# A change to a kernel

A Trainium2 kernel in raw Bass. Each change is traced through the code before it is run; then its result is given, and at the end why.

## The inputs

From the reference program:

~~~python
kernel_name = 'mk_gnn_preln_d1_gnn_r8_5a9f36'
_drawn_inputs = setup_inputs
def setup_inputs(seed: int=0):
    np.random.seed(seed)
    _w = jnp.asarray
    def _rec_inputs():
        import jax
        import jax.numpy as jnp
        _gk = jax.random.key(seed)
        x = -0.000202 + 1 * jax.random.normal(jax.random.fold_in(_gk, 1), (6250, 64), jnp.float32)
        src = jax.random.randint(jax.random.fold_in(_gk, 2), (200000,), 0, 6250, jnp.int32)
        dst = jax.random.randint(jax.random.fold_in(_gk, 3), (200000,), 0, 6250, jnp.int32)
        _o = jnp.argsort(dst, stable=True)
        src = src[_o]
        dst = dst[_o]
        return (x, src, dst)
    x, src, dst = _rec_inputs()
    def _L0_gnn_setup():
        import jax, jax.numpy as jnp
        import numpy as np
        N_NODES = 12500
        N_EDGES = 200000
        D = 64
        def _ngcf_conv(x, W1, W2, src, dst, n_nodes):
            ones = jnp.ones(src.shape[0], dtype=x.dtype)
            deg_out = jnp.clip(jax.ops.segment_sum(ones, src, num_segments=n_nodes), 1.0)
            deg_in = jnp.clip(jax.ops.segment_sum(ones, dst, num_segments=n_nodes), 1.0)
            norm = jax.lax.rsqrt(deg_out[src] * deg_in[dst])
            h_src = x[src]
            h_dst = x[dst]
            msg = (h_src @ W1 + h_src * h_dst @ W2) * norm[:, None]
            agg = jax.ops.segment_sum(msg, dst, num_segments=n_nodes)
            return x @ W1 + agg
        key = jax.random.key(seed)
        ks = jax.random.split(key, 8)
        s = 1.0 / np.sqrt(D)
        return {'x': jax.random.normal(ks[0], (N_NODES, D), dtype=jnp.float32), 'edge_src': jax.random.randint(ks[1], (N_EDGES,), 0, N_NODES, dtype=jnp.int32), 'edge_dst': jax.random.randint(ks[2], (N_EDGES,), 0, N_NODES, dtype=jnp.int32), 'W1_1': jax.random.normal(ks[3], (D, D), dtype=jnp.float32) * s, 'W2_1': jax.random.normal(ks[4], (D, D), dtype=jnp.float32) * s, 'W1_2': jax.random.normal(ks[5], (D, D), dtype=jnp.float32) * s, 'W2_2': jax.random.normal(ks[6], (D, D), dtype=jnp.float32) * s}
    _L0_gnn_all = _L0_gnn_setup()
    _L0_gnn_in = {k: v for k, v in _L0_gnn_all.items() if k in ('W1_1', 'W2_1', 'W1_2', 'W2_2')}
    del _L0_gnn_all
    return {'x': x, 'src': src, 'dst': dst, 'L0_gnn_W1_1': _L0_gnn_in['W1_1'], 'L0_gnn_W2_1': _L0_gnn_in['W2_1'], 'L0_gnn_W1_2': _L0_gnn_in['W1_2'], 'L0_gnn_W2_2': _L0_gnn_in['W2_2']}
def setup_inputs(seed=0):
    import zlib
    import numpy as np
    out = dict(_drawn_inputs(seed))
    spreads = {}
    factors = {}
    for name, (base, spread) in spreads.items():
        noise = np.random.default_rng([zlib.crc32(name.encode()), seed]).standard_normal(out[name].shape)
        drawn = base * np.exp(spread * noise) if base else spread * noise
        out[name] = jnp.asarray(drawn.astype(out[name].dtype))
    for name, factor in factors.items():
        out[name] = (out[name] * factor).astype(out[name].dtype)
    return out
~~~

## The kernel

This version passes the check below. Parts that the changes do not touch are left out, as marked.

~~~python
from contextlib import ExitStack
import concourse.bass as bass
from concourse import mybir
from concourse.alu_op_type import AluOpType as ALU
ACT = mybir.ActivationFunctionType
DT = mybir.dt
F32, I32, U32, I16, U16, U8 = DT.float32, DT.int32, DT.uint32, DT.int16, DT.uint16, DT.uint8
BF16, E4, E5, F32R = DT.bfloat16, DT.float8e4, DT.float8e5, DT.float32r
X_AXIS = mybir.AxisListType.X
N = 6250
E = 200000
D = 64
P = 128
NT = 49
NPAD = NT * P
EPS = 1e-5
HEAD = 522
NHEAD = 3 * P
EROWS = HEAD * (NHEAD + 2)
EPAIRS = HEAD * NHEAD + 2 * P
FAR = 8191
TILES = 25
WIN = P + 1
EC = 1566
EDGE_CUTS = (0, 170, 519, 868, 1217, EC)
NB = 13
BLOCK_TILES = [[0]] + [[2 * n - 1, 2 * n] for n in range(1, NB)]
BLOCK_NODES = [[NT - 1]] + [list(range(4 * (n - 1), 4 * n)) for n in range(1, NB)]
TILE_ID = [TILES - 1] + list(range(TILES - 1))
GROUPS = [P // 2] + [P] * (TILES - 1)
NARROW = [*range(24), NT - 1]
WIDE = range(24, 48)
# ... lines 33 to 39 stand in the diff
L2_ORDER = [11, 12] + list(range(1, 11)) + [0]
PER_BANK = 10
LAG = 10
CHECK = 1563
def slot(t):
    return t if t == NT - 1 else (t & ~3) + 2 * (t & 1) + ((t >> 1) & 1)
def x2_slot(t):
    return 0 if t == NT - 1 else t + 1
def column(hi):
    if hi == NT - 1:
        return hi
    return (hi & ~15) + 4 * (hi & 3) + ((hi >> 2) & 3)
class Line:
    def __init__(self, sem):
        self.sem, self.count, self.steps, self.seen = sem, 0, [], {}
        self.fast = None
    def after(self, *marks):
        for sem, value in marks:
            if self.seen.get(sem.name, 0) < value:
                self.seen[sem.name] = value
                self.steps.append(lambda e, s=sem, v=value: e.wait_ge(s, v))
    def do(self, fn):
        self.count += 1
        self.steps.append(lambda e: fn(e).then_inc(self.sem, 1))
        return (self.sem, self.count)
    def plain(self, fn):
        self.steps.append(fn)
    def dma(self, chan, fn):
        chan.count += 16
        self.steps.append(lambda e: fn(e).then_inc(chan.sem, 16))
        return (chan.sem, chan.count)
    def begin_general(self):
        self.fast, self.steps = self.steps, []
    def run(self, e, flag, flag_mark):
        for step in self.fast:
            step(e)
        e.wait_ge(*flag_mark)
        general = e.value_load(flag, min_val=0, max_val=1)
        with e.If(general):
            for step in self.steps:
                step(e)
def alternate(*parts):
    parts = list(parts)
    while parts:
        parts = [p for p in parts if next(p, parts) is not parts]
class Chan:
    def __init__(self, sem):
        self.sem, self.count = sem, 0
def ngcf_program(nc, x, srcp, headp, dstp, pairs, w11, w21, w12, w22, out):
    ctx = ExitStack()
    sb = lambda name, shape, dt: ctx.enter_context(nc.sbuf_tensor(name, shape, dt))
    sem = lambda name: ctx.enter_context(nc.semaphore(name))
    chan = lambda name: Chan(sem(name))
    spill = nc.dram_tensor("spill", [NB - 3, P, NT * 512], U8).ap()
    keep = nc.dram_tensor("keep", [P, TILES * WIN], I16).ap()
    spill0 = nc.dram_tensor("spill0", [P, NT * P], U8).ap()
    table = [nc.dram_tensor(f"table{i}", [NPAD, D], F32).ap() for i in range(2)]
    PE, DVE, AC, PO, SP = (Line(sem("s_" + n)) for n in ("pe", "dve", "act", "pool", "sp"))
    xx = sb("xx", [P, 25 * P], F32)
    X1_at = nc.sbuf_base
    X1 = sb("X1", [P, len(NARROW) * 384 + len(WIDE) * 512], U8)
    zone_at = nc.sbuf_base
    zone = sb("zone", [P, 2 * NT * 512 + NT * 512], U8)
    code_at = nc.sbuf_base
    code = sb("code", [P, 46080], U8)
    K16 = sb("K16", [P, 4, 2 * P], I16)
    pool_at = nc.sbuf_base
    pool = sb("pool", [P, 9216 + 3 * 4096], U8)
    scratch_at = nc.sbuf_base
    scratch = sb("scratch", [P, 13312], U8)
    l2ring = sb("l2ring", [P, 2, HEAD], I32)
    elring = sb("elring", [P, 4, WIN, 2], I32)
    h1p = sb("h1p", [P, 256], F32)
    rring = sb("rring", [P, 2, WIN], I16)
    krow = sb("krow", [P, 4, WIN], I16)
    room = scratch[:, :].bitcast(I16)
    prep = scratch[:, 0:3072].bitcast(I16).rearrange("p (a b) -> p a b", b=256)
    yl, yh = (scratch[:, o:o + 4096].bitcast(U32).rearrange("p (a b) -> p a b", b=256) for o in (3072, 7168))
    mask = scratch[:, 11264:13312].bitcast(BF16).rearrange("p (a b) -> p a b", b=512)
    identb = sb("identb", [P, P], BF16)
# ... lines 120 to 151 left out
    wide0 = [over(f"wide0_{i}", at, n * P).rearrange("p (t w) -> p t w", w=P)
# ... lines 153 to 161 left out
    S = x1bytes[:, 0:4 * EC].bitcast(I32)
# ... lines 163 to 187 left out
    pk = ctx.enter_context(nc.psum_tensor("pk", [P, 512], F32))
# ... lines 189 to 214 left out
        DVE.do(lambda e, t=t: e.memset(t[0:64, 64:128], 0.0))
# ... lines 216 to 225 left out
    DVE.do(lambda e: e.tensor_scalar(nb1[:, :], g2[:, :], -1.0, 0.5, op0=ALU.mult, op1=ALU.add))
    DVE.after(m_h)
    v_head = DVE.do(lambda e: e.tensor_scalar(headf[:, :], headi[:, :], -1.0, -0.5, op0=ALU.mult, op1=ALU.add))
    v_bias = DVE.do(lambda e: e.tensor_scalar(rb[:, :], g2[:, :], 2.0, None, op0=ALU.add))
    a_beyond, t_found, a_blk, v_base = {}, [], [], []
# ... lines 231 to 233 left out
    def find_blocks():
# ... lines 235 to 240 left out
        t_found.append(m)
        AC.after(m, v_hb)
        a_blk.append(AC.do(lambda e: e.activation(blk[:, :], pk[:, 448:448 + TILES], ACT.Relu, bias=hbias[:, 0:1], scale=0.5)))
    def block_bases():
        DVE.after(a_blk[0])
        v_base.append(DVE.do(lambda e: e.tensor_scalar(base[:, :], blk[:, :], float(HEAD), HEAD / 2.0, op0=ALU.mult, op1=ALU.add)))
# ... lines 247 to 257 left out
    def count_block(s):
# ... lines 259 to 262 left out
        a_off[s] = AC.do(lambda e: e.activation(off[:, s:s + 1], acc2[:, s:s + 1], ACT.Identity,
                                                bias=base[:, s:s + 1], scale=-0.5))
# ... lines 265 to 271 left out
    def rel(s):
# ... lines 273 to 275 left out
        a_rr[s] = AC.do(lambda e: e.activation(rring[:, s % 2, :], elring[:, s % 4, :, 1], ACT.Relu,
                                               bias=rb[:, s:s + 1], scale=-1.0))
    def key_rows(s):
# ... lines 279 to 281 left out
        v_krow[s] = DVE.do(lambda e: e.scalar_tensor_tensor(krow[:, s % 4, :], rring[:, s % 2, :], -8192.0,
                                                            elring[:, s % 4, :, 0], op0=ALU.mult, op1=ALU.add))
# ... lines 284 to 290 left out
    def key_transpose(n):
        PE.after(p_ident)
        if n >= 2:
            PE.after(v_din[0 if n == 2 else n - 1], *v_total)
        for i, s in enumerate(BLOCK_TILES[n]):
            PE.after(v_krow[s])
            t_tr[s] = PE.do(lambda e, i=i, s=s: e.transpose(
                key_bank(n)[:, 64 * i:64 * i + 64].bitcast(BF16), krow[:, s % 4, 0:P].bitcast(BF16), identb[:, :]))
    def block_keys(n):
        return K16[:, n % 4, 0:sum(GROUPS[s] for s in BLOCK_TILES[n])]
    def key_store(n):
        keys = block_keys(n)
        w = keys.shape[-1]
        DVE.after(t_tr[BLOCK_TILES[n][-1]])
        if n >= 4:
            DVE.after(v_prep[n - 4])
        if n >= 1:
            DVE.after(v_mask[n - 1])
        v_key[n] = DVE.do(lambda e: e.tensor_scalar(keys, key_bank(n)[:, 0:w // 2].bitcast(I16), 16384.0, None, op0=ALU.add))
        DVE.after(v_key[n])
        if n >= 2:
            DVE.after(t_din[n - 2])
        m = mask[:, n % 2, 0:2 * w].rearrange("p (g r) -> p g r", r=2)
        bit = m[:, :, 1].bitcast(I16)
        v_bit = DVE.do(lambda e: e.tensor_single_scalar(bit, keys, 0x2000, op=ALU.bitwise_and))
        DVE.do(lambda e: e.tensor_single_scalar(m[:, :, 0], keys, 8192.0, op=ALU.is_lt))
        DVE.after(v_bit)
        v_mask[n] = DVE.do(lambda e: e.tensor_single_scalar(m[:, :, 1], bit, 8192.0, op=ALU.is_equal))
# ... lines 319 to 361 left out
    def edge_powers(i):
# ... lines 363 to 368 left out
        mr = AC.do(lambda e: e.activation(r, m, ACT.Identity, bias=hbias[:, 2:3], scale=-1.0))
        AC.do(lambda e: e.activation(y[:, 1, :], m.bitcast(F32), ACT.Copy, scale=2.0 ** 95))
        AC.after(mr)
        a_power[i] = AC.do(lambda e: e.activation(y[:, 0, :], r.bitcast(F32), ACT.Copy))
    def edge_last(i):
# ... lines 374 to 376 left out
        a_last[i] = AC.do(lambda e: e.activation(edge_words(i)[1][:, :, 8], h, ACT.Relu, bias=hbias[:, 3:4], scale=32.0))
    def edge_values(i):
# ... lines 379 to 382 left out
        v_value[i] = DVE.do(lambda e: e.scalar_tensor_tensor(value.bitcast(F32), dg, -3.0, mh.bitcast(F32), op0=ALU.add, op1=ALU.mult))
# ... lines 384 to 386 left out
        for k, sign in enumerate((-1.0, 1.0)):
            a_value[i] = AC.do(lambda e, k=k, sign=sign: e.activation(yv[:, k, :], value.bitcast(F32), ACT.Relu, scale=sign))
# ... lines 389 to 429 left out
    def inverse_steps(src, dst, t0=0, t1=NT):
# ... lines 431 to 440 left out
        m = DVE.do(lambda e: e.scalar_tensor_tensor(c, c, -0.5, s_, op0=ALU.mult, op1=ALU.mult))
        yield
        DVE.after(m)
        v_inv[0] = DVE.do(lambda e: e.scalar_tensor_tensor(d, c, 1.5, b, op0=ALU.add, op1=ALU.mult))
# ... lines 445 to 452 left out
    total = pk[:, 384:384 + NT]
    def out_histogram():
        AC.after(t_hist[len(EDGE_CUTS) - 2])
        a_hist.append(AC.do(lambda e: e.activation(hist, pb[0][0:64, 0:33], ACT.Copy, scale=16384.0)))
    def out_digits():
# ... lines 458 to 465 left out
        v_digits.append(DVE.do(lambda e: e.tensor_copy(digits, digit)))
        DVE.do(lambda e: e.tensor_reduce(chk[0:64, 17:18], hist, axis=X_AXIS, op=ALU.max))
    t_total, v_total = [], []
    def out_sums():
        PE.after(*v_digits, p_perm)
        for u in range(2):
            m = PE.do(lambda e, u=u: e.matmul(total, perm[:, 64 - 64 * u:192 - 64 * u], digits[:, u, :], start=(u == 0), stop=(u == 1)))
        t_total.append(m)
    def out_degrees():
        DVE.after(*t_total)
        m = DVE.do(lambda e: e.tensor_single_scalar(dout, total, 1.0, op=ALU.max))
        v_total.append(DVE.do(lambda e: e.tensor_reduce(chk[:, 18:19], total, axis=X_AXIS, op=ALU.add)))
# ... lines 478 to 480 left out
    def norm_mean(loaded):
# ... lines 482 to 484 left out
        return DVE.do(lambda e: e.tensor_single_scalar(mean, mean, -1.0 / D, op=ALU.mult))
    def first_means():
# ... lines 487 to 489 left out
        DVE.do(lambda e: e.tensor_single_scalar(mean[:, 0:MEAN], mean[:, 0:MEAN], -1.0 / D, op=ALU.mult))
    def tile_means(tiles):
        AC.after(m_x, p_ident)
        for t in tiles:
            junk = cut(scratch, 3072 + 256 * (t - MEAN), 256, F32)
            a_mean[t] = AC.do(lambda e, t=t, junk=junk: e.activation(junk, xrv[:, t, :], ACT.Copy, scale=-1.0 / D,
# ... lines 496 to 503 left out
    def norm_scale_a():
        DVE.after(*a_sq.values())
        root(var, DVE.do(lambda e: e.tensor_scalar(var, var, 1.0 / D, EPS, op0=ALU.mult, op1=ALU.add)))
# ... lines 507 to 510 left out
    def norm_shift():
        split = lambda t, o: t[:, 0:48].rearrange(o, a=2, b=2)
        DVE.after(*a_mean.values(), *t_found)
# ... lines 514 to 516 left out
        v_shift.append(DVE.do(lambda e: e.tensor_add(hv[:, 48], xrv[:, 48], mean[:, 48:49].to_broadcast([P, D]))))
# ... lines 518 to 527 left out
    def norm_relu(m):
        DVE.after(m)
        n = RELU
        v_h.append(DVE.do(lambda e: e.scalar_tensor_tensor(hv[:, 0:n, :], hv[:, 0:n, :], 0.0, bcast(rstd, range(n)),
                                                           op0=ALU.max, op1=ALU.mult)))
        AC.after(m)
        for q in range(n, NT):
            m = AC.do(lambda e, q=q: e.activation(hv[:, q, :], hv[:, q, :], ACT.Relu, scale=rstd[:, q:q + 1]))
        v_h.append(m)
# ... lines 537 to 539 left out
    def norm_apply(t, m, to):
        AC.after(m)
        AC.do(lambda e: e.activation(to[:, t, :], xrv[:, t, :], ACT.Relu, bias=mean[:, t:t + 1], scale=rstd[:, t:t + 1]))
# ... lines 543 to 546 left out
    def h_transpose(n):
# ... lines 548 to 560 left out
        a_xx0[n] = AC.do(lambda e: e.activation(xx[:, block_cols(n)], bank[:, 0:w], ACT.Copy))
# ... lines 562 to 564 left out
    def first_products(blocks):
# ... lines 566 to 581 left out
        q_done.append(AC.do(lambda e: e.activation(to, bank[:, 0:o], ACT.Copy)))
# ... lines 583 to 599 left out
    def split_input(m_rout):
# ... lines 601 to 611 left out
        for k in range(last + 2):
            if k < last:
# ... lines 614 to 619 left out
                a_hi[k] = AC.do(lambda e, k=k, n=n: e.activation(part(k, 0), F[k % 2](n), ACT.Copy))
            if 0 <= k - 1 < last:
# ... lines 622 to 627 left out
                else:
# ... lines 629 to 632 left out
                    a_mid[q] = AC.do(lambda e, q=q, n=n: e.activation(part(q, 1), R[q % 2](n), ACT.Copy))
# ... lines 634 to 640 left out
    v_prep, v_low, v_high, v_code, t_built, a_built = {}, {}, {}, {}, {}, {}
# ... lines 642 to 650 left out
        ts(P1, 3, 10, AND, SHL)
        yield
        m1 = ts(P2, 0x1C, 5, AND, SHL)
        yield
        ts(KK, 5, 3, SHR, AND)
        yield
        ts(QQ, 11, 0xB, SHR, AND)
        yield
        DVE.after(m1)
        m3 = DVE.do(lambda e: e.scalar_tensor_tensor(c(EL), c(P1), 16256.0, c(P2), op0=ALU.add, op1=ALU.add))
        yield
        ts(EH, 0x780, 1, AND, SHL)
        DVE.after(m3)
        m4 = ts(P2, 0x2000, 6, AND, SHR)
        yield
        DVE.after(m4)
        v_prep[n] = DVE.do(lambda e: e.scalar_tensor_tensor(c(EH), c(EH), 16256.0, c(P2), op0=ALU.add, op1=ALU.add))
    def prepare(n):
        alternate(prepare_steps(n))
    def pick(n, y, which, e_):
        w = sum(GROUPS[s] for s in BLOCK_TILES[n])
        DVE.after(v_prep[n])
        if n:
            DVE.after(v_code[BLOCK_TILES[n - 1][-1]])
        for k in range(4):
            m = DVE.do(lambda e, k=k: e.scalar_tensor_tensor(y[:, k, 0:w], which[:, 0:w], float(k), e_[:, 0:w].bitcast(BF16),
                                                             op0=ALU.is_equal, op1=ALU.mult))
        return m
    def low_values(n):
        v_low[n] = pick(n, yl, KK, EL)
    def high_values(n):
        v_high[n] = pick(n, yh, QQ, EH)
    def columns(s):
        n = 0 if s == 0 else (s + 1) // 2
        o = P * BLOCK_TILES[n].index(s)
        return n, slice(o, o + GROUPS[s]), GROUPS[s]
    def low_word_steps(s, js=range(8)):
        n, c, g = columns(s)
        lo = code_buffer(s)[0]
        if s == 0:
            DVE.after(a_last[4], a_value[4])
        elif s == 1:
            DVE.after(t_built[0])
        elif s == 2:
            DVE.after(t_hist[4])
        elif s >= 3:
            DVE.after(t_built[s - 2])
            if s == 4:
                DVE.after(t_applied[0])
        DVE.after(v_low[n])
        for j in js:
            op, k = (ALU.logical_shift_left, 5 - j) if j <= 5 else (ALU.logical_shift_right, j - 5)
            DVE.do(lambda e, j=j, op=op, k=k: e.tensor_scalar(
                lo[:, 0:g, j:32:8].rearrange("p g k -> p k g"), yl[:, :, c], k, 0x20202020, op0=op, op1=ALU.bitwise_and))
            yield
    def low_words(s, js=range(8)):
        alternate(low_word_steps(s, js))
    def high_words(s):
        n, c, g = columns(s)
        hi = code_buffer(s)[1]
        DVE.after(v_high[n])
        for j in range(4):
            op, k = (ALU.logical_shift_left, 5 - 2 * j) if j <= 2 else (ALU.logical_shift_right, 1)
            nk = 4 if j == 0 else 3
            v_code[s] = DVE.do(lambda e, j=j, op=op, k=k, nk=nk: e.tensor_scalar(
                hi[:, 0:g, j:j + 4 * nk - 3:4].rearrange("p (h g) k -> p h k g", h=2),
                yh[:, 0:nk, c].rearrange("p k (h g) -> p h k g", h=2), k, 0x60606060, op0=op, op1=ALU.bitwise_and))
    def codes(s):
        low_words(s)
        high_words(s)
    bank_use = [0]
    bank_free = {}
    t_applied, m_spill = {}, {}
    def codes_parts(s):
        steps = low_word_steps(s)
        for _ in steps:
            yield
        high_words(s)
        yield
    def a_block(n):
# ... lines 731 to 737 stand in the diff
        bank_use[0] += 1
        if b in bank_free:
            PE.after(bank_free[b])
        else:
            PE.after(*a_hist)
        for i in range(ng):
            s, g = BLOCK_TILES[n][(g0 + i) // P], (g0 + i) % P
            lo, hi = code_buffer(s)
            half, c = i // (ng // 2), NT * (i % (ng // 2))
            PE.after(v_code[s])
            f = lambda e, lo=lo, hi=hi, g=g, half=half, c=c: e.matmul(
                pbb[b][:, half, c:c + NT], lo[:, g, :].bitcast(E5), hi[:, g, :].bitcast(E5)[:, 0:NT], start=True, stop=True)
            if i == ng - 1 or g == GROUPS[s] - 1:
                t_built[s] = PE.do(f)
            else:
                PE.plain(f)
        AC.after(t_built[s])
        if n >= 2:
            AC.after(t_applied[n - 2])
        if n >= 3:
            AC.after(m_spill[n - 2])
        o = a_block(n).bitcast(U16)[:, :, g0:g0 + ng].rearrange("p h (b g) -> p b g h", b=2)
        bank_free[b] = AC.do(lambda e: e.activation(
            o, pbb[b][:, :, 0:NT * (ng // 2)].rearrange("p b (g h) -> p b g h", h=NT), ACT.Copy, scale=16384.0))
        a_built[n] = bank_free[b]
    ch_sp = [chan(f"d_sp{i}") for i in range(2)]
    def spill_block(n):
        SP.after(a_built[n])
        m_spill[n] = SP.dma(ch_sp[n % 2], lambda e: e.dma_start(spill[n - 1] if n else spill0,
                                                                a_block(n).rearrange("p h w -> p (h w)")))
    seq = [0]
    t_pair, v_pair, a_wide0 = {}, {}, []
    HI_AT = {column(hi): hi for hi in range(NT)}
    HI_OF = {slot(hi): hi for hi in range(NT)}
    a_t, v_s = {}, {}
    def widen_pair(n, p):
        g = len(PAIRS) * (n - 1) + p
        o, A = wide1[g % 3], a_block(n)[:, PAIRS[p]:PAIRS[p] + 2, :]
        ready = [a_built[n], *([t_pair[g - 3]] if g >= 3 else [])]
        if p in WIDE_BY_DVE:
            DVE.after(*ready)
            v_pair[g] = DVE.do(lambda e: e.tensor_scalar(o, A, 1.0 / 512, None, op0=ALU.mult))
        else:
            AC.after(*ready)
            v_pair[g] = AC.do(lambda e: e.activation(o, A, ACT.Copy, scale=1.0 / 512))
    def widen_first():
# ... lines 784 to 790 stand in the diff
        seq[0] += 1
        bank = acc[k % 2]
        w = P * len(BLOCK_NODES[n])
        A8 = a_block(n).bitcast(E4)
        last = len(NARROW) - 1
        def main(i):
            t = NARROW[i]
            if i == 0:
                PE.after(a_built[n])
                if k >= 2:
                    PE.after(v_s[k - 2])
                else:
                    PE.after(*a_xx0.values(), *q_done)
            PE.after(v_x1[t])
            f = lambda e: e.matmul(bank[:, 0:w], X1v[:, i, 0:128], A8[:, column(HI_OF[t]), 0:w], start=(i == 0), stop=(i == last))
            if i == last:
                t_applied[n] = PE.do(f)
            else:
                PE.plain(f)
        def low(i, half, a=0, b=w):
            PE.plain(lambda e: e.matmul(bank[64 * half:64 * half + 64, a:b], X1v[:, i, 128:192], A8[:, column(HI_OF[NARROW[i]]), a:b],
                                        start=False, stop=False, skip_group_check=True))
        def mains(i):
            main(i)
            main(i + 1)
        def lows(a, b):
            for i in range(a, b - 1, 2):
                low(i, 0)
                low(i + 1, 1)
            if (b - a) % 2:
                low(b - 1, 0, 0, w // 2)
# ... lines 822 to 828 stand in the diff
                PE.after(v_x1[t])
                t_pair[g] = PE.do(lambda e, t=t, moving=moving: e.matmul(bank[:, 0:w], X1f[:, t - WIDE[0], :], moving,
                                                                         start=False, stop=False))
        def end(a):
            PE.after(v_x1[NARROW[last]])
            lows(a, last + 1)
            main(last)
        steps, done, low_done, pairs = [], 0, 0, 0
        for kind in FIRST_PLAN if n == 0 else PLAN:
            if kind == "M":
                steps.append((lambda i=done: mains(i), False))
                done += 2
            elif kind == "L":
                steps.append((lambda a=low_done, b=done: lows(a, b), False))
                low_done = done
            elif kind == "P":
                steps.append((lambda p=pairs: pair(p), False))
                pairs += 1
            elif kind == "E":
                steps.append((lambda a=low_done: end(a), False))
            else:
                steps[-1] = (steps[-1][0], True)
        return k, steps
    v_v, t_lin, v_hp, a_h1, a_xx, t_h1t, v_out, m_out = {}, {}, {}, {}, {}, {}, {}, {}
    ch_o = [chan(f"d_o{i}") for i in range(2)]
    ch_r = [chan(f"d_r{i}") for i in range(2)]
    m_res = {}
    def lin_copy(k, n, layer):
        bank, w, down = acc[k % 2], P * len(BLOCK_NODES[n]), slice(64, 128)
        AC.after(t_applied[n + 100 * layer])
        if k >= 1:
            AC.after(v_s[k - 1])
        a_t[k] = AC.do(lambda e: e.activation(T[down, 0:w], bank[down, 0:w], ACT.Copy))
    def lin_sum_steps(k, n, layer):
        bank, uv = acc[k % 2], UV[k % 2]
        up, down = slice(0, 64), slice(64, 128)
        parts = [(up, down, slice(0, 256)), (down, up, slice(256, 512))] if n else [(down, up, slice(0, P))]
        DVE.after(a_t[k])
        if k >= 2:
            DVE.after(t_lin[k - 2])
        for s_, _, c in parts:
            v_s[k] = DVE.do(lambda e, s_=s_, c=c: e.tensor_add(uv[s_, c], bank[up, c], T[down, c]))
        yield
        DVE.after(v_s[k], a_xx[n] if layer else a_xx0[n])
        for s_, v_, c in parts:
            v_v[k] = DVE.do(lambda e, s_=s_, v_=v_, c=c: e.tensor_mul(uv[v_, c], uv[s_, c], xx[s_, block_cols(n)]))
    def lin_a(k, n, layer):
        lin_copy(k, n, layer)
        alternate(lin_sum_steps(k, n, layer))
    def lin_b(k, n, layer):
        PE.after(v_v[k], m_w, v_wq)
        if k >= 1:
            PE.after(v_hp[k - 1])
        else:
            PE.after(q_done[-2], q_done[-1])
        if layer:
            PE.after(a_xx[L1_ORDER[-1]])
        x0 = block_cols(n).start
        for i in range(len(BLOCK_NODES[n])):
            w = (WA if n and i < 2 else WB)[layer]
            m = PE.do(lambda e, i=i, w=w: e.matmul(pq[:, 64 * i:64 * i + 64], UV[k % 2][:, P * i:P * i + P], w[:, :],
                                                  start=True, stop=True))
        if not layer:
            t_lin[k] = m
        elif n:
            for i in range(2):
                t_lin[k] = PE.do(lambda e, i=i: e.matmul(pq[:, 256 + P * i:256 + P * i + P], xx[:, x0 + P * i:x0 + P * i + P],
                                                         WQ[layer][:, :], start=True, stop=True))
        else:
            t_lin[k] = PE.do(lambda e: e.matmul(pq[:, 256:256 + D], xx[:, x0:x0 + P], WQ[layer][:, D:2 * D], start=True, stop=True))
    def lin_c_steps(k, n, layer):
        tiles = BLOCK_NODES[n]
        nt = len(tiles)
        v3 = lambda t: t[:, 0:D * nt].rearrange("p (t d) -> p t d", d=D)
        DVE.after(t_lin[k], v_rin[n])
        if not layer:
            DVE.after(a_q[n])
        if prev_split[0]:
            DVE.after(prev_split[0])
        m = DVE.do(lambda e: e.scalar_tensor_tensor(v3(tmp), v3(pq[:, 0:256]), 1.0 if layer else 512.0, bcast(rin, tiles), op0=ALU.mult, op1=ALU.mult))
# ... lines 909 to 932 left out
        m = DVE.do(lambda e: e.scalar_tensor_tensor(f, v3(hp), 0.0, bcast(rout, tiles), op0=ALU.max, op1=ALU.mult))
# ... lines 934 to 946 left out
    def lin_d(k, n):
# ... lines 948 to 958 left out
        a_xx[n] = AC.do(lambda e: e.activation(xx[:, block_cols(n)], pq[:, 256:256 + w], ACT.Copy))
# ... lines 960 to 989 left out
    def widen(q):
# ... lines 991 to 996 left out
        ready = [m_load[j, h]] if j >= 2 else [a_built[n]]
        if q >= RING:
            ready.append(t_chunk[q - RING])
# ... lines 1000 to 1004 left out
        a_wide[q] = AC.do(lambda e: e.activation(o[:, BY_DVE:CHUNK, :], A[:, BY_DVE:CHUNK, :], ACT.Copy))
# ... lines 1006 to 1025 left out
    def check_graph():
# ... lines 1027 to 1062 left out
        flag_mark.append(DVE.do(lambda e: e.tensor_single_scalar(flag[:, :], chk[0:1, 5:6], 0.5, op=ALU.is_gt)))
# ... lines 1064 to 1108 left out
    edge_matmuls(2)
    edge_fields(3)
    edge_powers(3)
    edge_values(3)
    tile_means(range(38, 49))
    search(2)
    rel(0)
    search(3)
    edge_last(3)
    rel(1)
    edge_low(3)
    edge_high(3)
    norm_shift()
    key_rows(0)
    key_rows(1)
    first_squares()
    edge_fields(4)
    edge_powers(4)
    edge_values(4)
    rel(2)
    rel(3)
    edge_last(4)
    search(4)
    tile_squares(range(SQUARE, NT))
    edge_matmuls(3, 0, 100)
    key_transpose(0)
    edge_matmuls(3, 100)
    edge_low(4)
    key_rows(2)
    key_rows(3)
    key_transpose(1)
    edge_high(4)
    m_var = first_variances()
    edge_matmuls(4)
    key_store(0)
    prepare(0)
    key_store(1)
    DVE.after(m_var)
    norm_scale_a()
    low_values(0)
    high_values(0)
    rel(4)
    search(5)
    search(6)
    m_scale = inverse(var, rstd)
    norm_relu(m_scale)
    in_degrees(0)
    in_degrees(1)
    key_rows(4)
    rel(5)
    rel(6)
    search(7)
    search(8)
    codes(0)
    prepare(1)
    out_histogram()
    in_clip(0)
    in_clip(1)
    in_root(0)
    in_root(1)
    for n in [*range(1, 13), 0]:
        h_transpose(n)
        if n == 4:
            out_digits()
            out_sums()
            key_rows(5)
            in_scale_b(0)
            in_scale_b(1)
        if n == 10:
            out_degrees()
    key_rows(6)
    for item in build_banks(0):
        build(0, item)
    key_transpose(2)
    low_values(1)
    m_rout = inverse(dout, rout)
    for blocks in ((0, 1), (2, 3), (4, 5), (6, 7), (8, 9), (10, 11), (12,)):
        first_products(blocks)
    high_values(1)
    codes(1)
# ... lines 1189 to 1195 stand in the diff
    next(woven)
    for k, _ in enumerate(splitting):
        if between:
            f, *args = between.pop(0)
            f(*args)
        if k == 2:
            in_degrees(2)
        if k == 5:
            in_clip(2)
        if k == 6:
            in_root(2)
        next(woven, None)
    for _ in woven:
        pass
    assert not between
    widen_first()
    def run_steps(n, steps, banks, then):
        for j, (step, build_next) in enumerate(steps):
            step()
            if build_next and banks:
                build(n + 1, banks.pop(0))
            for f in then.get(j, ()):
                f()
        assert not banks
# ... lines 1220 to 1228 stand in the diff
        if n <= NB - 3:
            spill_block(n)
        then = {}
        at = lambda j, f, *a: then.setdefault(j, []).append(lambda: f(*a))
        pk_, pn = prev
        widen_pair(n, 0)
        lin_copy(pk_, pn, 0)
        if n == 1:
            widen_pair(n, 1)
        if n < NB - 1:
            second = BLOCK_TILES[n + 1][1]
            low_words(second)
        if n > 1:
            widen_pair(n, 1)
        if n < NB - 1:
            high_words(second)
        sums_ = lin_sum_steps(pk_, pn, 0)
        next(sums_)
        widen_pair(n, 2)
        alternate(sums_)
        for j, p in WIDEN_AT:
            at(j, widen_pair, n, p)
        if n < NB - 2:
            at(3, in_degrees, n + 2)
            at(9, in_clip, n + 2)
        if n < NB - 3:
            for s in BLOCK_TILES[n + 3]:
                at(4, rel, s)
                at(9, key_rows, s)
        at(9, lin_b, pk_, pn, 0)
        parts = [lin_c_steps(pk_, pn, 0)]
        if n < NB - 2:
            first = BLOCK_TILES[n + 2][0]
            at(11, in_root, n + 2)
            parts.append(prepare_steps(n + 2))
            at(13, low_values, n + 2)
            at(14, high_values, n + 2)
            at(14, low_words, first, range(4))
            at(18, alternate, low_word_steps(first, range(4, 8)), in_scale_steps(n + 2))
            at(18, high_words, first)
        at(9, alternate, *parts)
        at(15, lin_relu, pk_, pn)
        at(18, lin_d, pk_, pn)
        if n + 4 < NB:
            at(6, search, BLOCK_TILES[n + 4][0])
            at(13, search, BLOCK_TILES[n + 4][1])
        if n + 3 < NB:
            at(20, key_transpose, n + 3)
            at(20, key_store, n + 3)
        if n == NB - 2:
            checking = check_graph()
            for j in (6, 9, 14, 20, 20):
                at(j, next, checking)
        if n == NB - 1:
            at(13, load_residual, NB, L2_ORDER[0])
            at(13, load_residual, NB + 1, L2_ORDER[1])
            for j in (13, 20):
                at(j, next, checking)
            for q in range(3):
                at(22, widen, q)
        run_steps(n, steps, build_banks(n + 1) if n < NB - 1 else [], then)
        prev = (k, n)
    widen(3)
    for j, n in enumerate(L2_ORDER):
        k = NB + j
        layer = 1 if j else 0
        lin_a(prev[0], prev[1], layer)
        for c in range(CHUNKS):
            products(CHUNKS * j + c)
            if c == 2:
                lin_b(prev[0], prev[1], layer)
                lin_c(prev[0], prev[1], layer)
                if j and k + 1 < 2 * NB:
                    load_residual(k + 1, L2_ORDER[j + 1])
            if c == 3 and not layer:
                lin_relu(prev[0], prev[1])
            if c == 4 and not layer:
                lin_d(prev[0], prev[1])
            widen(CHUNKS * j + c + RING)
            if j and c == 4:
# ... lines 1309 to 1343 left out
    def transposed(b, src, nt):
# ... lines 1345 to 1351 left out
        AC.do(lambda e: e.activation(gx[:, 512 * b:512 * b + P * nt], pq[:, 0:P * nt], ACT.Copy))
# ... lines 1353 to 1453 left out
    for layer in range(2):
# ... lines 1455 to 1462 left out
        for b in range(NB):
# ... lines 1464 to 1469 left out
            mark = AC.do(lambda e, b=b, r=r, w=w: e.activation(U[r, 0:w], sums[b % 7][r, 0:w], ACT.Copy))
# ... lines 1471 to 1489 left out
            else:
                mark = DVE.do(lambda e, tiles=tiles, v3=v3: e.scalar_tensor_tensor(
                    v3(xf), v3(hp), 0.0, bcast(rout, tiles), op0=ALU.max, op1=ALU.mult))
# ... lines 1493 to 1503 left out
def kernel(**inputs):
# ... lines 1505 to 1509 left out
    srcp[:E] = src
    dstp = np.full((EROWS,), FAR, dst.dtype)
    dstp[:E] = dst
    pairs = np.zeros((EPAIRS, 2), src.dtype)
    pairs[:E, 0] = src
    pairs[:, 1] = FAR
    pairs[:E, 1] = dst
# ... lines 1517 to 1528 left out
~~~

## The check

Each version is built for the chip and then run in the instruction-level simulator with its race detector on. The run must end, and the outputs must be finite and agree with the reference within bounds. A version can fail by a data race, a semaphore race, a deadlock, NaN or inf, wrong values, a read of memory that it has not written, or a refusal by the build. The simulator fills memory that was never written with NaN and refuses most reads of bytes that still belong to an earlier tile.

## Change 1, to the kernel above

~~~diff
--- before.py
+++ after.py
@@ -33,7 +33,7 @@
 PAIRS = [*range(18, 32, 4), *range(32, 48, 2)]
 CHUNK = 7
 PLAN = "MBMMBMBL" "MPBMPBPPBMPBMPBL" "MPBPPBMPBMPBMPBE"
-FIRST_PLAN = "MBMBMBML" "MBMBMBML" "MBMMML" + "P" * 12 + "E"
+FIRST_PLAN = "MMMMMMMML" "MBMBMBMBL" "PBPBPB" + "P" * 9 + "E"
 WIDE_BY_DVE = (1, 2, 4, 5, 7, 8, 10)
 WIDEN_AT = ((6, 3), (8, 4), (9, 5), (10, 6), (12, 7), (14, 8), (17, 9), (18, 10), (19, 11))
 L1_ORDER = list(range(NB))
@@ -731,7 +731,8 @@
         return Asm if n == 0 else Abuf[n % 2]
     def build_banks(n):
         total = sum(GROUPS[s] for s in BLOCK_TILES[n])
-        return [(g0, min(2 * PER_BANK, total - g0)) for g0 in range(0, total, 2 * PER_BANK)]
+        runs = [(0, P), (P, total)] if n == 1 else [(0, total)]
+        return [(g0, min(2 * PER_BANK, b - g0)) for a, b in runs for g0 in range(a, b, 2 * PER_BANK)]
     def build(n, item):
         g0, ng = item
         b = bank_use[0] % 2
@@ -784,7 +785,8 @@
         AC.after(a_built[0], *t_found)
         outside, inside = Asm[:, 16:32, :].rearrange("p (a b) w -> p a b w", b=4)[:, :, 2:4, :], Asm[:, 32:48, :]
         AC.do(lambda e: e.activation(wide0[0][:, 0:8, :].rearrange("p (a b) w -> p a b w", b=2), outside, ACT.Copy, scale=1.0 / 512))
-        AC.do(lambda e: e.activation(wide0[0][:, 8:20, :], inside[:, 0:12, :], ACT.Copy, scale=1.0 / 512))
+        DVE.after(a_built[0], *t_found)
+        a_wide0.append(DVE.do(lambda e: e.tensor_scalar(wide0[0][:, 8:20, :], inside[:, 0:12, :], 1.0 / 512, None, op0=ALU.mult)))
         a_wide0.append(AC.do(lambda e: e.activation(wide0[1], inside[:, 12:16, :], ACT.Copy, scale=1.0 / 512)))
     def apply_steps(n):
         k = seq[0]
@@ -822,7 +824,7 @@
                 low(b - 1, 1, w // 2, w)
         def pair(p):
             g = len(PAIRS) * (n - 1) + p
-            PE.after(v_pair[g] if n else a_wide0[0])
+            PE.after(*([v_pair[g]] if n else a_wide0))
             for i in range(2):
                 t = slot(HI_AT[PAIRS[p] + i])
                 moving = wide1[g % 3][:, i, :] if n else wide0[p // 10][:, 2 * (p % 10) + i, :]
@@ -1189,7 +1191,7 @@
     splitting = split_input(m_rout)
     next(splitting)
     key_store(2)
-    between = [(build, 1, item) for item in build_banks(1)[:6]]
+    between = [(build, 1, item) for item in build_banks(1)[:7]]
     build(*between.pop(0)[1:])
     woven = codes_parts(2)
     next(woven)
@@ -1220,9 +1222,9 @@
     k, steps = apply_steps(0)
     spill_block(0)
     first, second = BLOCK_TILES[2]
-    run_steps(0, steps, build_banks(1)[6:], {
+    run_steps(0, steps, build_banks(1)[7:], {
         0: [lambda: alternate(prepare_steps(2), in_scale_steps(2)), lambda: low_values(2), lambda: high_values(2), lambda: codes(first)],
-        18: [lambda: key_transpose(3), lambda: key_store(3)]})
+        9: [lambda: key_transpose(3), lambda: key_store(3)]})
     prev = (k, 0)
     for n in L1_ORDER[1:]:
         k, steps = apply_steps(n)
~~~

### Trace

1. The diff, hunk by hunk.
- `FIRST_PLAN` reorders block 0's apply steps (PE, `acc[0]`, X1, `wide0`).
- `build_banks` cuts block 1 at group 128, which affects the `pbb` halves and the columns of `Abuf[1]`.
- `widen_first` moves `wide0[0][:, 8:20, :]` from ACT to DVE, adds a DVE wait, and gives `a_wide0` two marks.
- `pair` waits for every entry of `a_wide0`.
- `between` takes seven items.
- `run_steps` for block 0 takes items from 7 on, and `key_transpose(3)`/`key_store(3)` move from step 18 to step 9.

2. Do the plan's counts fit? The new string has 8+4 = 12 `M`, so `mains` covers i = 0..23, and `E` adds `main(24)`. `NARROW` has 25 entries, so this fits. `P` counts 3+9 = 12, and `PAIRS` has 4+8 = 12. `L` gives `lows(0,16)` and `lows(16,24)`, and `end(24)` gives `lows(24,25)`. That last call takes the odd branch over both column halves, as before. Every low runs once, after its `main(i)` waited for `v_x1[t]`. `start` is true only on `main(0)`, whose output spans all 128 partitions and all w = 128 columns, so the later lows and pairs accumulate. `stop` remains on `main(24)`, issued last. The sum has the same terms.

3. Items: block 1 has `runs = [(0,128),(128,256)]`. The first run starts at 0,20,...,100 with 20 groups and at 120 with 8. The second starts at 128,148,...,228 with 20 and at 248 with 8. That is 14 items, seven before and seven after. `B` counts 4+3 = 7, so `assert not banks` holds. For ng = 8, `ng // 2` is 4, and both halves and the `(b g)` rearrangement divide. Columns 120..127 and 248..255 close the ranges, so nothing in `Abuf[1]` is skipped. Other blocks get `[(0,total)]`: block 0 keeps 20,20,20,4 and the later ones keep 13 items.

4. Do the two `pbb` banks still alternate safely? Block 0 uses four items, and block 1 now uses 14 instead of 13, so block 2 starts on the other parity. `PE.after(bank_free[b])` refers to the last evacuation of that very bank, whichever parity it is. The evacuation waits `t_built[s]`, which is set at `i == ng - 1`. Each matmul starts its own group and nothing accumulates. Parity does not matter on the printed lines.

5. Does the `between` list drain? One item is popped directly, and six go at k = 0..5. The same loop must reach k == 6 for `in_root(2)`, so at least seven trips are expected. The length of `split_input` is left out. The items are all tile 1, guarded by `PE.after(v_code[1])`, and `codes(1)` was issued before. Item 6 used to span tiles 1 and 2; it now needs no `v_code[2]`, so it cannot wait on the unfinished woven codes.

6. Is `t_built[1]` complete when `codes(3)` captures it? `first` is 3, and `low_word_steps(3)` emits `DVE.after(t_built[1])` after step 0. Step 0 no longer carries a build, since the string begins `MM`. Without item 6 in `between` the mark would be stale, but item 6 ends at g = 127 and sets `t_built[1]` during the splitting loop. The mark covers all reads of tile 1's codes. Tile 2's codes come from `codes_parts(2)`, drained before `apply_steps(0)`; `low_words(4)` captures `t_built[2]` in block 1, after the item at 248.

7. Steps: indices 0..7 `M`, 8 `L`, 9..12 `M`, 13 `L`, 14..25 `P`, 26 `E`. Hence index 9 exists. `key_transpose(3)` waits `v_din[2]`, `v_total`, `v_krow[5]` and `v_krow[6]`. `in_degrees(2)` is issued at k == 2 of the splitting, and both key rows are issued earlier still. Could PE and DVE then wait on each other? DVE has `codes(3)` ahead of `key_store(3)`, waiting on `t_built[1]`, which PE issued long before. PE's transpose waits only on DVE marks that precede the codes. No cycle forms.

8. Buffers of `key_store(3)`: K16 slot 3 is a first use for keys, mask slot 1 waits `t_din[1]`, and `v_mask[2]` is waited. No other callback stood between index 0 and old index 18, so DVE's sequence is unchanged. On PE, the transpose moves ahead of mains, lows, pairs and builds that use `acc[0]`, `pbb` and not `pk`. The previous reader of the key columns, `key_store(2)`, precedes `v_din[2]` on DVE. The bodies of `key_bank` and `in_degrees` are left out.

9. Is the DVE read of Asm ordered? The new `DVE.after(a_built[0], *t_found)` covers ACT's last evacuation of block 0. Operand form: `widen_pair` already issues the same DVE `tensor_scalar` with `1.0 / 512` from `a_block` into a wide tile, so the instruction kind is accepted, and all operands are SBUF.

10. Is the reader ordered? `a_wide0` holds the DVE mark, then the ACT mark of `wide0[1]`. The ACT write of `wide0[0][:, 0:8]` has no own entry, but it precedes the marked one on ACT. The Trainium skill's PSUM page says the ScalarE and VectorE queues are strict FIFO, and each instruction increments the line's semaphore on completion, so the last count includes it. `PE.after(*(...))` waits for both before step 14. Tiles 0:8, 8:20 and `wide0[1]` 0:4 add to 24 = 2*12.

11. Who used the bytes of `wide0[0][:, 8:20]` before? DVE now has `a_built[0]`, `t_found` and whatever it saw while splitting. ACT work after `a_built[0]` is the first products, block 1 evacuations, split copies and `in_root(2)`. In the split, the DVE residual naturally follows `a_hi` and `a_mid`, but those waits and the address of `wide0` are left out. The scratch area is unlikely, because `low_values(2)` writes `yl` while `wide0` lives. No printed line shows a conflicting access.

12. Release of `wide0[0]`: `low_word_steps(4)` waits `t_applied[0]`, which is `main(24)`, after all pairs and hence after both widenings. DVE's own Asm read is earlier on the same engine and waited by PE. That covers the new reader as well.

13. Forecast: counts, captured marks and waits agree. The riskiest new access is the DVE write into `wide0[0][:, 8:20, :]`. It is closed toward its reader by `PE.after(*([v_pair[g]] if n else a_wide0))` and toward its source by `DVE.after(a_built[0], *t_found)`. A race with an earlier owner of those bytes is the residual risk. A pass is expected.

Verdict before the run: it passes the check (chance of passing: 77 in 100).

### Result

The version passed the check.

## Why change 1 passed

A near version failed with a data race:

~~~text
RaceCondition: Single-core race (core 0)
WRITE(code) without proper synchronization with prior op READ(code) which is PE instruction #1926, but this WRITE is only synchronized with PE instructions through #1891.
Prior Instruction I-6688 :  PE Matmult wait:S[s_act]>=170 out=[dt.float32@pbb0_set:[[1024, 128], [1, 49]]] in=[dt.float8e5@code_set+22624:[[46080, 128], [1, 49]], dt.float8e5@code_set+15360:[[46080, 128], [1, 128]]] start_tensor_calc=True stop_tensor_calc=True tile_size=(128, 128) tile_position=(0, 0) 
[cut]
~~~

From that version to this one:

~~~diff
--- before.py
+++ after.py
@@ -732,5 +732,6 @@
     def build_banks(n):
         total = sum(GROUPS[s] for s in BLOCK_TILES[n])
-        return [(g0, min(2 * PER_BANK, total - g0)) for g0 in range(0, total, 2 * PER_BANK)]
+        runs = [(0, P), (P, total)] if n == 1 else [(0, total)]
+        return [(g0, min(2 * PER_BANK, b - g0)) for a, b in runs for g0 in range(a, b, 2 * PER_BANK)]
     def build(n, item):
         g0, ng = item
@@ -1191,5 +1192,5 @@
     next(splitting)
     key_store(2)
-    between = [(build, 1, item) for item in build_banks(1)[:6]]
+    between = [(build, 1, item) for item in build_banks(1)[:7]]
     build(*between.pop(0)[1:])
     woven = codes_parts(2)
@@ -1222,5 +1223,5 @@
     spill_block(0)
     first, second = BLOCK_TILES[2]
-    run_steps(0, steps, build_banks(1)[6:], {
+    run_steps(0, steps, build_banks(1)[7:], {
         0: [lambda: alternate(prepare_steps(2), in_scale_steps(2)), lambda: low_values(2), lambda: high_values(2), lambda: codes(first)],
         9: [lambda: key_transpose(3), lambda: key_store(3)]})
~~~

The weakest place is the reuse of tile 1's code buffer by tile 3. `codes(first)` runs as a callback of step 0 in block 0. There `low_word_steps(3)` emits `DVE.after(t_built[s - 2])` with whatever `t_built[1]` holds at that moment.

In the near version the groups were cut as 0, 20, ..., 100, 120, and `[:6]` stopped at group 119. The item 120..139, which holds tile 1's last eight groups, was left for `run_steps`. The new `FIRST_PLAN` begins `MM`, so step 0 carries no build and the captured mark covered only groups up to 119. The message fits. A WRITE of `code`, synchronized with PE only through #1891, meets the READ by PE #1926, a matmul from `code_set` into `pbb0_set`. The operands name the group. `code_set+15360` is 120 times the 128 bytes that one group takes in `lo`. `code_set+22624` is 128 times 128 plus 120 times the 52 bytes that one group takes in `hi`. With tile 1's buffer at offset 0 (`code_buffer` is left out), the read is group 120. The count agrees: 18 mains and 16 lows stand between group 119 and group 120, so group 120 is 35 PE instructions after #1891.

Here `runs = [(0, P), (P, total)]` ends the seventh item at 127, and `[:7]` issues it during splitting. So `t_built[1]` is final before the capture. In the original kernel the plan began `MB`. `run_steps` issues the build before the `then` callbacks, so the item 120..139 had already set `t_built[1]` at `g == GROUPS[s] - 1`.

The rule comes from the code: `after` records the mark's value when called, so later reads are not covered. The message confirms it.

The trace in hindsight. The forecast was right. Step 6 decided it: it names the capture of `t_built[1]` after a step 0 without a build, and says the mark would be stale without item 6 in `between`. The near run shows that race. One sentence of step 2 is false: `end(24)` issues `lows(24, 25)` before `main(24)`, so the lows of i = 24 do not come after their main's wait. They are covered by `PE.after(v_x1[NARROW[last]])` in `end`, so the conclusion stands. The recount holds: 14 items, seven before and seven after, 27 steps indexed 0..26, seven `B`, twelve `P`.

Steps 5, 8 and 11 leaned on left-out lines: the length of `split_input`, the bodies of `key_bank` and `in_degrees`, and the address of `wide0`. The pass settles for the simulator the doubt about earlier owners of `wide0[0][:, 8:20, :]`, and that the build list drains. Chip behaviour was not run.

To carry over. When a schedule string moves builds relative to a callback that captures a "last reader" mark, list which items are issued before the capture and check that they include the last group reading the buffer. An item that spans two tiles can leave the first tile's mark short.
